# A change to a kernel

A Trainium2 kernel in raw Bass. Each change is traced through the code before it is run; then its result is given, and at the end why.

## The inputs

From the reference program:

~~~python
kernel_name = 'mk_conv_seq_d1_conv_nhwc192_r4_ff4c45'
~~~

The reference program's inputs, by name, type and shape:

~~~text
x: float32 [16, 56, 56, 48]
L0_conv_norm1_g: float32 [48]
L0_conv_norm1_b: float32 [48]
L0_conv_qkv_w: float32 [48, 144]
L0_conv_qkv_b: float32 [144]
L0_conv_rpb_table: float32 [169, 6]
L0_conv_proj_w: float32 [48, 48]
L0_conv_proj_b: float32 [48]
L0_conv_norm2_g: float32 [48]
L0_conv_norm2_b: float32 [48]
L0_conv_fc1_w: float32 [48, 192]
L0_conv_fc1_b: float32 [192]
L0_conv_fc2_w: float32 [192, 48]
L0_conv_fc2_b: float32 [48]
~~~

## The kernel

This version passes the check below. Parts that the changes do not touch are left out, as marked.

~~~python
import numpy as np
import concourse.bass as bass
from concourse import mybir
from contextlib import ExitStack
B, H, W, C = 16, 56, 56, 48
WS, SS, NH = 7, 3, 6
N = WS * WS
HD = C // NH
HID = 4 * C
NWX = W // WS
EPS = 1e-5
UW = 16
UNITS = B * (H // WS) * NWX // UW
EDGE = UNITS - UNITS // (H // WS)
TOK = UW * N
CH = 7
PT = TOK // CH
HALF = TOK // 2
PAIRS = UW // 2
G, HP = 2, 3
GP = 64
AP_ = GP + N
FULL = 128
# ... lines 24 to 29 stand in the diff
SX, SWT = 4096.0, 64.0
SQ = 16.0
SB = SQ * SQ
SM = 4096.0
SV = 64.0
SO = 256.0
LOGP = 8 * float(np.log(2.0))
WQ = 0
WK = FULL
WV = 2 * FULL
WF1 = WV + C
WF1B = WF1 + FULL
WP = WF1B + 2 * FULL
WCOLS = WP + C
HTOK = 4 * PT
GW = HTOK + FULL - PT
TLAG = 3
PLAG = 5
def exists(u):
    return not isinstance(u, int) or 0 <= u < UNITS
def done(u):
    return min(max(u + 1, 0), UNITS) if isinstance(u, int) else u + 1
def wait(engine, semaphore, value):
    if not (isinstance(value, int) and value <= 0):
        engine.wait_ge(semaphore, value)
def t_pair(t, slot):
    return (t - 1, slot - TLAG) if slot >= TLAG else (t - 2, slot - TLAG + PAIRS)
def v_pair(t, slot):
    return (t - 1, slot - PLAG) if slot >= PLAG else (t - 2, slot - PLAG + PAIRS)
def lin_at(t, k):
    if not isinstance(t, int):
        return 6 * t + 1 + k
    return (4 * done(t) + (min(k, 4) if exists(t + 1) else 0) + done(t - 4) + (1 if k > 4 and exists(t - 3) else 0)
            + done(t - 1) + (1 if k > 5 and exists(t) else 0))
def swin_block_kernel(nc, x, weights, gains, shifts, w2, b2, rpb, headrow_d, grow_d, maskt, ident, onescol, out):
    f32, f16 = mybir.dt.float32, mybir.dt.float16
    ALU, ACT, AX = mybir.AluOpType, mybir.ActivationFunctionType, mybir.AxisListType
    ctx = ExitStack()
    with ctx:
        def sb(name, shape, dt, within=ctx):
            return within.enter_context(nc.sbuf_tensor(name, shape, dt))
        def sem(name):
            return ctx.enter_context(nc.semaphore(name))
        xres = sb("xres", [PT, UNITS, CH * C], f32)
        nmean = sb("nmean", [PT, CH], f32)
        xc = [sb(f"xc{i}", [PT, CH, C], f32) for i in range(2)]
        sq = sb("sq", [PT, CH, C], f32)
        ssum = sb("ssum", [PT, CH], f32)
        sqsum = sb("sqsum", [PT, CH], f32)
        var = sb("var", [PT, CH], f32)
        rstd = sb("rstd", [PT, CH], f32)
        mhalf = sb("mhalf", [PT, CH], f32)
        xn = sb("xn", [PT, CH, C], f32)
        xtok = sb("xtok", [PT, CH, FULL], f16)
        wh = sb("wh", [HL, WCOLS], f16)
        wl = sb("wl", [HL, WCOLS], f16)
        w2h = sb("w2h", [128, 3, C], f16)
        w2l = sb("w2l", [128, 3, C], f16)
        b2t = sb("b2t", [PT, C], f32)
        idt = sb("idt", [FULL, FULL], f16)
        banks = [ctx.enter_context(nc.psum_tensor(f"bank{i}", [128, 512], f32)) for i in range(7)]
        psT = ctx.enter_context(nc.psum_tensor("psT", [128, 1024], f16))
        lin, sc, st, po = banks[0], banks[1:3], banks[3:5], banks[5:7]
        s_x = [sem(f"x_loaded{i}") for i in range(2)]
        s_const = sem("constants_loaded")
# ... lines 95 to 103 left out
        s_pow = sem("rstd_ready")
        s_xn = sem("normalized")
        s_xhi = sem("x_high_ready")
        s_xlo = sem("x_low_ready")
        s_xtp = sem("x_transposed")
        s_xT = sem("xT_ready")
        s_lin = sem("lin_full")
        s_linfree = sem("lin_free")
        s_high = sem("qk_high_ready")
# ... lines 113 to 119 stand in the diff
        s_mtp = sem("m_transposed")
        s_mT = sem("mT_ready")
        s_mrow = sem("m_rows_written")
        s_st = sem("tscores_full")
        s_exp = sem("probs_ready")
        s_pl = sem("probs_low_ready")
        s_pv = sem("pv_done")
        s_rsum = sem("rsum_ready")
# ... lines 128 to 130 left out
        s_otp = sem("o_transposed")
        s_OT = sem("OT_ready")
        s_pads = sem("mlp_pads_ready")
        s_h = sem("hidden_full")
        s_g = sem("gelu_ready")
        s_gl = sem("gelu_low_ready")
        s_x1b = sem("x1_with_bias")
# ... lines 138 to 144 stand in the diff
            nc.vector.tensor_reduce(ssum[:, :], x_of(u), AX.X, ALU.add).then_inc(s_sum, 1)
        def ln_mean(dve, n):
            dve.wait_ge(s_sum, n)
            nc.vector.tensor_scalar(nmean[:, :], ssum[:, :], -1.0 / C, None, ALU.mult).then_inc(s_mean, 1)
        def ln_centre(pool, u, par, n):
            wait(pool, s_xn, n - 2)
            pool.wait_ge(s_mean, n)
            nc.gpsimd.tensor_tensor(xc[par][:, :, :], x_of(u), nmean[:, :].unsqueeze(2).to_broadcast([PT, CH, C]),
                                    ALU.add).then_inc(s_xc, 1)
        def ln_square(act, par, n):
            wait(act, s_sqsum, n - 1)
            act.wait_ge(s_xc, n)
            nc.scalar.activation(sq[:, :, :], xc[par][:, :, :], ACT.Square).then_inc(s_sq, 1)
        def ln_sum_squares(dve, n):
            dve.wait_ge(s_sq, n)
            wait(dve, s_var, n - 1)
            nc.vector.tensor_reduce(sqsum[:, :], sq[:, :, :], AX.X, ALU.add).then_inc(s_sqsum, 1)
        def ln_variance(dve, n):
            dve.wait_ge(s_sqsum, n)
            nc.vector.tensor_scalar(var[:, :], sqsum[:, :], 1.0 / C, EPS, ALU.mult, ALU.add).then_inc(s_var, 1)
        def ln_rsqrt(pool, n):
            wait(pool, s_xn, n - 1)
            pool.wait_ge(s_var, n)
            nc.gpsimd.tensor_tensor(rstd[:, :], var[:, :], mhalf[:, :], ALU.pow).then_inc(s_pow, 1)
        def ln_scale(pool, par, n):
            wait(pool, s_xlo, n - 1)
            pool.wait_ge(s_pow, n + 1)
            nc.gpsimd.tensor_tensor(xn[:, :, :], xc[par][:, :, :], rstd[:, :].unsqueeze(2).to_broadcast([PT, CH, C]),
                                    ALU.mult).then_inc(s_xn, 1)
        def ln_high(act, n):
            act.wait_ge(s_xn, n)
            wait(act, s_xtp, n - 1)
            nc.scalar.activation(xtok[:, :, 0:C], xn[:, :, :], ACT.Copy, scale=SX).then_inc(s_xhi, 1)
        def ln_low(dve, n):
            dve.wait_ge(s_xhi, n)
            nc.vector.scalar_tensor_tensor(xtok[:, :, C:2 * C], xn[:, :, :], SX, xtok[:, :, 0:C],
                                           ALU.mult, ALU.subtract).then_inc(s_xlo, 1)
        def x_transposes(pe, n):
            pe.wait_ge(s_xlo, n)
            for c in range(CH):
                i = nc.tensor.transpose(psT[:, c * PT:(c + 1) * PT], xtok[:, c, :], idt[0:PT, 0:PT])
            i.then_inc(s_xtp, 1)
        actx = ExitStack()
        ctx.enter_context(actx)
# ... lines 189 to 194 stand in the diff
        rpb32 = sba("rpb32", [AP_, 2, COLS], f32)
        mask32 = sba("mask32", [AP_, 4, COLS], f32)
# ... lines 197 to 213 stand in the diff
        m16 = sba("m16", [AP_, FULL], f16)
        mT = sba("mT", [HP * UW, AP_], f16)
        p32 = [sba(f"p32_{i}", [AP_, 2, HP, N], f32) for i in range(4)]
        ph = [sba(f"ph{i}", [AP_, HP, 2, GP], f16) for i in range(4)]
        pl = [sba(f"pl{i}", [AP_, HP, 2, GP], f16) for i in range(4)]
        rsum = sba("rsum", [AP_, 2, 4 * HP * 2 * G], f32)
        on = sba("on", [AP_, PAIRS, C], f32)
        otok = sba("otok", [AP_, PAIRS, FULL], f16)
        OT = sba("OT", [HL, TOK + FULL - PT], f16)
        def v_src(w, g):
            return lin[w * GP:w * GP + N, 0:PAIRS * C].rearrange("p (a g d) -> p a g d", g=G, d=HD)[:, :, g, :]
        def v_dst(V, par, w, g):
            return V[par][g * GP:g * GP + N, w, :, :, g * CP:g * CP + HD].rearrange("p a h d -> p (a h) d")
# ... lines 227 to 242 left out
        def wrapped(u, late):
            return u >= EDGE if isinstance(u, int) else late
        block = actx.enter_context(nc.Block())
        @block.sync
        def _(sp):
            def load(u, par):
                wait(sp, s_x[par], 8 * (u - par))
# ... lines 250 to 271 stand in the diff
            nc.gpsimd.memset(mhalf[:, :], -0.5).then_inc(s_pow, 1)
            pool.wait_ge(s_pow, 1)
            def step(t, par, late):
                def low(u, p):
                    pool.wait_ge(s_exp, PAIRS * u + p + 1)
                    nc.gpsimd.tensor_tensor(pl[p % 4][:, :, :, 0:N].rearrange("p a w n -> p w a n"), p32[p % 4][:, :, :, :],
                                            ph[p % 4][:, :, :, 0:N].rearrange("p a w n -> p w a n"),
                                            ALU.subtract).then_inc(s_pl, 1)
                for s in range(PAIRS):
                    u, p = t_pair(t, s)
                    if exists(u):
                        low(u, p)
                    if exists(t + 2):
                        if s == 1:
                            ln_centre(pool, t + 2, par, t + 3)
                        if s == 3:
# ... lines 288 to 307 stand in the diff
        @block.scalar
# ... lines 309 to 319 stand in the diff
                    for w in range(2):
                        for g in range(G):
                            i = nc.scalar.activation(v_dst(Vh, par, w, g), v_src(w, g), ACT.Copy, scale=SV / (SX * SWT))
                    i.then_inc(s_vhigh, 1)
                def exp(u, p):
                    act.wait_ge(s_st, PAIRS * u + p + 1)
                    wait(act, s_pv, PAIRS * u + p - 3)
                    src = st[p % 2][0:AP_, 0:2 * COLS].rearrange("p (w a n) -> p w a n", w=2, n=N)
                    nc.scalar.activation(ph[p % 4][:, :, :, 0:N].rearrange("p a w n -> p w a n"), src, ACT.Exp,
                                         scale=1.0 / SB)
                    nc.scalar.activation(p32[p % 4][:, :, :, :], src, ACT.Exp, scale=1.0 / SB).then_inc(s_exp, 1)
                for s in range(PAIRS):
# ... lines 332 to 337 left out
                    u, p = t_pair(t, s)
                    if exists(u):
                        exp(u, p)
                    if exists(t - 3) and s == 1:
                        act.wait_ge(s_otp, done(t - 3))
                        nc.scalar.activation(OT[:, 0:TOK].rearrange("p (w n) -> p w n", n=N),
                                             psT[0:HL, :].rearrange("p (w n) -> p w n", n=GP)[:, :, 0:N],
# ... lines 345 to 355 stand in the diff
                    if exists(t + 2) and s == 7:
                        act.wait_ge(s_xtp, done(t + 2))
                        nc.scalar.activation(xT[par][:, :, 0:N], psT[0:HL, 0:TOK].rearrange("p (w n) -> p w n", n=N),
                                             ACT.Copy).then_inc(s_xT, 1)
            def prepare():
                act.wait_ge(s_prep, 1)
            attention_phase(act, step, prepare)
        @block.tensor
        def _(pe):
            pe.wait_ge(s_const, NCONST)
            nc.tensor.matmul(banks[0][0:HL, 0:WF1], shift[:, 0, :], w32[0:C, 0:WF1], start=True, stop=True).then_inc(s_prep_p, 1)
            nc.tensor.matmul(banks[1][0:HL, 0:WP - WF1], shift[:, 1, :], w32[0:C, WF1:WP], start=True, stop=True)\
              .then_inc(s_prep_p, 1)
            def step(t, par, late):
                def lin_free(k):
                    wait(pe, s_linfree, lin_at(t, k))
                def qk_piece(j):
                    col = (WK, WQ)[j // 2]
                    if j == 0:
                        pe.wait_ge(s_xT, done(t + 1))
                    lin_free(j)
                    tok = xT[1 - par][:, 8 * (j % 2):8 * (j % 2) + 8, 0:N]
                    nc.tensor.matmul(lin[:, 0:HALF], wh[:, col:col + FULL], tok, start=True, stop=False)
                    nc.tensor.matmul(lin[:, 0:HALF], wl[:, col:col + FULL], tok, start=False, stop=True).then_inc(s_lin, 1)
                def v_piece():
                    lin_free(5)
                    for p in range(PAIRS):
                        tok = xT[par][:, 2 * p:2 * p + 2, :].rearrange("p w n -> p (w n)")
                        dst = lin[:, p * C:(p + 1) * C]
                        nc.tensor.matmul(dst, tok, wh[:, WV:WV + C], start=True, stop=False)
                        i = nc.tensor.matmul(dst, tok, wl[:, WV:WV + C], start=False, stop=True)
                    i.then_inc(s_lin, 1)
                def bias_pair(bank, table, in_last_strip, p, start):
                    kind = 2 * in_last_strip
                    if p % 4 == 3:
                        src = table[:, kind:kind + 2, :]
                    else:
                        src = table[:, kind:kind + 1, :].to_broadcast([AP_, 2, COLS])
                    nc.tensor.matmul(bank[:, 0:2 * COLS].rearrange("p (w n) -> p w n", w=2), idt[0:AP_, :], src,
                                     start=start, stop=False, skip_group_check=True)
# ... lines 396 to 422 stand in the diff
                    if p == 0:
                        pe.wait_ge(s_linfree, lin_at(t, 0))
                    if p % 4 == 0:
                        wait(pe, s_norm, 2 * (u - 1) + p // 4 + 1)
                    for hp in range(HP):
                        at = (p % 4 * HP + hp) * 2 * G * CP
                        dst = po[p // 4][:, at:at + 2 * G * CP].rearrange("p (w n) -> p w n", w=2)
                        for k, (pr, v) in enumerate(((ph, Vh), (ph, Vl), (pl, Vh))):
                            i = nc.tensor.matmul(dst, pr[p % 4][:, hp, :, :].rearrange("p w n -> p (w n)"),
                                                 v[upar][:, :, p, hp, :], start=(k == 0), stop=(k == 2))
                    i.then_inc(s_pv, 1)
                for s in range(PAIRS):
# ... lines 435 to 437 left out
                    if s + 1 < PAIRS and exists(t):
                        scores(t, par, s + 1)
                    if s + 1 == PAIRS and exists(t + 1):
                        scores(t + 1, 1 - par, 0)
                    if exists(t - 1) and s == 0:
                        pe.wait_ge(s_m16, done(t - 1))
                        pe.wait_ge(s_xT, done(t + 1))
                        nc.tensor.transpose(psT[:, 0:AP_], m16[:, :], idt[0:AP_, 0:AP_]).then_inc(s_mtp, 1)
                    if exists(t - 3) and s == 1:
                        pe.wait_ge(s_olo, done(t - 3))
                        pe.wait_ge(s_mT, done(t - 1))
                        for k in range(PAIRS):
                            i = nc.tensor.transpose(psT[:, k * FULL:k * FULL + AP_], otok[:, k, :], idt[0:AP_, 0:AP_])
# ... lines 451 to 456 left out
                    if exists(t - 3) and s == 4:
                        pe.wait_ge(s_OT, done(t - 3))
                        lin_free(4)
                        for c in range(CH):
                            tok = OT[:, c * PT:c * PT + FULL]
                            dst = lin[:, c * C:(c + 1) * C]
                            nc.tensor.matmul(dst, tok, wh[:, WP:WP + C], start=True, stop=False)
                            i = nc.tensor.matmul(dst, tok, wl[:, WP:WP + C], start=False, stop=True)
# ... lines 465 to 467 left out
                    if exists(t + 2) and s == 7:
                        wait(pe, s_mT, done(t - 1))
                        wait(pe, s_OT, done(t - 3))
                        x_transposes(pe, t + 3)
            def prepare():
                pe.wait_ge(s_prep, 1)
            attention_phase(pe, step, prepare)
        @block.vector
        def _(dve):
            chain = [0]
            def link(i):
# ... lines 479 to 486 stand in the diff
            nc.vector.memset(xtok[:, :, HL:FULL], 0.0)
            nc.vector.memset(otok[:, :, 2 * C:HL], SO)
            nc.vector.memset(otok[:, :, HL:FULL], 0.0)
            nc.vector.memset(on[:, :, :], 0.0)
            nc.vector.memset(OT[:, TOK:TOK + FULL - PT], 0.0)
            for k in (*ph, *pl):
                nc.vector.memset(k[:, :, :, N:GP], 1.0)
            nc.vector.memset(m16[:, :], 0.0)
            flat = "p w n -> p (w n)"
# ... lines 496 to 511 stand in the diff
                    for w in range(2):
                        for g in range(G):
# ... lines 514 to 521 stand in the diff
                        wait(dve, s_m16, done(t - 1))
                    nc.vector.tensor_reduce(rowmax[:, 2 * p:2 * p + 2, :],
                                            sc[p % 2][0:AP_, 0:2 * COLS].rearrange("p (a n) -> p a n", n=N),
                                            AX.X, ALU.max).then_inc(s_max, 1)
                def invert_sums(b):
                    dve.wait_ge(s_pv, PAIRS * (t - 2) + 4 * b + 4)
                    sums = po[b][0:AP_, 0:4 * HP * 2 * G * CP].rearrange("p (a d) -> p a d", d=CP)[:, :, HD]
                    nc.vector.reciprocal(rsum[:, b, :], sums).then_inc(s_rsum, 1)
                def normalize(b):
                    dve.wait_ge(s_rsum, 2 * (t - 2) + b + 1)
                    for w in range(2):
                        r = slice(w * GP, w * GP + N)
                        o = po[b][r, 0:4 * HP * 2 * G * CP].rearrange("p (a w g d) -> p a w g d", w=2, g=G, d=CP)[:, :, w, :, :]
                        dst = on[r, 4 * b:4 * b + 4, :].rearrange("p a (h g d) -> p (a h) g d", g=G, d=HD)
                        rs = rsum[r, b, :].rearrange("p (a w g) -> p a w g", w=2, g=G)[:, :, w, :]
                        i = nc.vector.tensor_tensor(dst, o[:, :, :, 0:HD], rs.unsqueeze(3).to_broadcast([N, 4 * HP, G, HD]),
                                                    ALU.mult)
                    i.then_inc(s_norm, 1)
                for s in range(PAIRS):
# ... lines 541 to 547 left out
                    if exists(t):
                        rmax(s)
                    if exists(t + 2) and s == 0:
                        ln_mean(dve, t + 3)
                    if exists(t + 2) and s == 3:
                        ln_variance(dve, t + 3)
                    if exists(t + 1):
                        if s == 1 or s == 2:
# ... lines 556 to 571 stand in the diff
                        nc.vector.tensor_copy(mT[:, :], psT[0:HP * UW, 0:AP_]).then_inc(s_mT, 1)
                    if exists(t - 2) and s == 2:
                        normalize(0)
                    if exists(t - 3) and s == 5:
                        dve.wait_ge(s_lin, lin_at(t, 4) + 1)
                        y = lin[0:PT, 0:CH * C].rearrange("p (c n) -> p c n", n=C)
                        nc.vector.scalar_tensor_tensor(x_of(t - 3), y, 1.0 / (SO * SWT), x_of(t - 3),
# ... lines 579 to 591 stand in the diff
                        v_low()
                    if exists(t) and s == 7:
                        dve.wait_ge(s_max, PAIRS * done(t))
                        nc.vector.tensor_scalar(m16[:, 0:HP * UW].rearrange("p (a w) -> p a w", a=HP),
                                                rowmax[:, :, :].rearrange("p w a -> p a w"), -1.0 / SM, LOGP * SB / SM,
                                                ALU.mult, ALU.add).then_inc(s_m16, 1)
                    if exists(t - 2) and s == 7:
                        dve.wait_ge(s_ohi, done(t - 2))
                        nc.vector.tensor_tensor(otok[:, :, C:2 * C], on[:, :, :], otok[:, :, 0:C],
                                                ALU.subtract).then_inc(s_olo, 1)
            def prepare():
                dve.wait_ge(s_const, NCONST)
                dve.wait_ge(s_prep_p, 2)
                row = w32[2 * C:HL, :]
                link(nc.vector.tensor_tensor(row[:, 0:WF1], row[:, 0:WF1], banks[0][2 * C:HL, 0:WF1], ALU.add))
                link(nc.vector.tensor_tensor(row[:, WF1:WP], row[:, WF1:WP], banks[1][2 * C:HL, 0:WP - WF1], ALU.add))
# ... lines 608 to 616 stand in the diff
                for k, (hi, lo) in enumerate(((bs_h, None), (bt_h, bt_l))):
                    for a in range(4):
                        both = p32[a][:, 0, :, :].rearrange(f)
                        link(nc.vector.tensor_tensor(both, mask32[:, a, :], rpb32[:, k, :], ALU.add))
                        link(nc.vector.tensor_scalar(hi[:, a, :], both, SB, None, ALU.mult))
                        if lo is not None:
                            link(nc.vector.scalar_tensor_tensor(lo[:, a, :], both, SB, hi[:, a, :], ALU.mult, ALU.subtract))
                nc.vector.memset(rowmax[:, :, :], 0.0).then_inc(s_prep, 1)
            attention_phase(dve, step, prepare)
        actx.close()
        hT = [sb(f"hT{i}", [HL, TOK], f16) for i in range(2)]
        gel = sb("gel", [128, 3, HTOK], f32)
        gh = [sb(f"gh{i}", [128, 3, GW], f16) for i in range(2)]
        gl = [sb(f"gl{i}", [128, 3, GW], f16) for i in range(2)]
        ybuf = [sb(f"ybuf{i}", [PT, CH * C], f32) for i in range(2)]
# ... lines 632 to 639 left out
        block = ctx.enter_context(nc.Block())
        @block.sync
        def _(sp):
            def step(t, par):
                if exists(t - 1):
                    sp.wait_ge(s_yo, done(t - 1))
                    sp.dma_start(out[bass.ds(t - 1, 1), :, :].rearrange("u p n -> p (u n)"),
                                 ybuf[1 - par][:, :]).then_inc(s_store[1 - par], 16)
            mlp_phase(sp, step)
            for par in range(2):
                sp.wait_ge(s_store[par], 16 * UNITS // 2)
        @block.gpsimd
        def _(pool):
            def step(t, par):
# ... lines 654 to 659 left out
                if exists(t + 4):
                    nc.gpsimd.tensor_tensor(x_of(t + 4), x_of(t + 4), b2t[:, :].unsqueeze(1).to_broadcast([PT, CH, C]),
                                            ALU.add).then_inc(s_x1b, 1)
            mlp_phase(pool, step)
        @block.scalar
        def _(act):
            def step(t, par):
                def gelu(k):
                    act.wait_ge(s_h, 3 * t + k + 1)
                    wait(act, s_gl, 3 * (t - 1) + k + 1)
                    hb = banks[3 * par + k]
                    cols = HTOK if k == 0 else 3 * PT
                    if k == 0:
                        wait(act, s_y, t - 1)
                    for dst in (gh[par], gel):
                        i = nc.scalar.activation(dst[:, k, 0:cols], hb[:, 0:cols], ACT.Gelu, scale=1.0 / (SX * SWT))
                        if k == 2:
                            i = nc.scalar.activation(dst[0:64, k, cols:HTOK], hb[0:64, cols:HTOK], ACT.Gelu,
                                                     scale=1.0 / (SX * SWT))
# ... lines 679 to 686 left out
                if exists(t + 1):
                    act.wait_ge(s_xtp, n - 3)
                    nc.scalar.activation(hT[1 - par][:, :], psT[0:HL, 0:TOK], ACT.Copy).then_inc(s_xT, 1)
# ... lines 690 to 696 left out
        @block.tensor
        def _(pe):
            def step(t, par):
                if exists(t):
                    pe.wait_ge(s_xT, t + 1 + UNITS)
                    wait(pe, s_g, 3 * (t - 1))
                    for k in range(2):
                        lo, hi = (0, HTOK) if k == 0 else (HTOK, TOK)
                        dst = banks[3 * par + k][:, 0:hi - lo]
                        nc.tensor.matmul(dst, wh[:, WF1:WF1 + FULL], hT[par][:, lo:hi], start=True, stop=False)
                        nc.tensor.matmul(dst, wl[:, WF1:WF1 + FULL], hT[par][:, lo:hi], start=False, stop=True).then_inc(s_h, 1)
                    for k in range(2):
                        lo, hi = (0, HTOK) if k == 0 else (HTOK, TOK)
                        col = WF1B + k * FULL
                        for m, wt in enumerate((wh, wl)):
                            i = nc.tensor.matmul(banks[3 * par + 2][:, 0:hi - lo], wt[:, col:col + FULL], hT[par][:, lo:hi],
                                                 start=(k == 0 and m == 0), stop=(k == 1 and m == 1), skip_group_check=True)
                    i.then_inc(s_h, 1)
                if exists(t - 1):
                    pe.wait_ge(s_gl, 3 * t)
                    wait(pe, s_yo, t - 1)
                    for c in range(CH):
                        k, at = c // 4, (c % 4) * PT
                        dst = banks[6][:, c * C:(c + 1) * C]
                        terms = [(a[1 - par], r, wt, j) for r, j in ((k, 0), (2, 1 + k))
                                 for a, wt in ((gh, w2h), (gh, w2l), (gl, w2h))]
                        for m, (a, r, wt, j) in enumerate(terms):
                            i = nc.tensor.matmul(dst, a[:, r, at:at + FULL], wt[:, j, :], start=(m == 0), stop=(m == 5))
# ... lines 725 to 729 left out
        @block.vector
        def _(dve):
            nc.vector.memset(gel[64:128, 2, 3 * PT:HTOK], 0.0)
# ... lines 733 to 735 left out
            def step(t, par):
                def split(k):
                    dve.wait_ge(s_g, 3 * t + k + 1)
                    cols = 3 * PT if k == 1 else HTOK
                    nc.vector.tensor_tensor(gl[par][:, k, 0:cols], gel[:, k, 0:cols], gh[par][:, k, 0:cols],
                                            ALU.subtract).then_inc(s_gl, 1)
# ... lines 742 to 758 left out
                if exists(t - 1):
                    dve.wait_ge(s_y, done(t - 1))
                    dve.wait_ge(s_x1b, done(t - 1))
                    wait(dve, s_store[1 - par], 8 * (t - 1 - (1 - par)))
                    nc.vector.scalar_tensor_tensor(ybuf[1 - par][:, :].rearrange("p (c n) -> p c n", n=C),
                                                   banks[6][0:PT, 0:CH * C].rearrange("p (c n) -> p c n", n=C),
                                                   1.0 / SWT, x_of(t - 1), ALU.mult, ALU.add).then_inc(s_yo, 1)
            mlp_phase(dve, step)
def _windows(x):
    x = np.roll(x, (-SS, -SS), axis=(1, 2)).reshape(B, H // WS, WS, NWX, WS, C)
    x = x.transpose(1, 0, 3, 2, 4, 5).reshape(UNITS, CH, PT, C)
    return np.ascontiguousarray(x.transpose(0, 2, 1, 3)).reshape(UNITS, PT, CH * C)
def _image(y):
    y = y.reshape(UNITS, PT, CH, C).transpose(0, 2, 1, 3).reshape(H // WS, B, NWX, WS, WS, C)
    y = y.transpose(1, 0, 3, 2, 4, 5).reshape(B, H, W, C)
    return np.ascontiguousarray(np.roll(y, (SS, SS), axis=(1, 2)))
def _weights(qkv_w, qkv_b, proj_w, proj_b, fc1_w, fc1_b):
# ... lines 776 to 778 left out
    w = np.zeros((HL, WCOLS), np.float32)
    for k, at in enumerate((WQ, WK)):
        cols = qkv[:, k * C:(k + 1) * C].reshape(HL, HP, G, HD)
        for quadrant in range(4):
            c = at + quadrant * KQ
            w[:, c:c + KD] = cols[:, :, quadrant % 2, :].reshape(HL, KD)
    w[2 * C, WK + MROW:WK + MROW + G] = SM / SQ
    w[:, WV:WV + C] = qkv[:, 2 * C:3 * C]
# ... lines 787 to 789 left out
    w[:, WF1B + FULL + 64:WF1B + 2 * FULL] = fc1[:, 128:HID]
    w[:, WP:WP + C] = stack(proj_w, proj_b)
    return w
def _position_bias(table):
    i = np.arange(N)
    r, c = i // WS, i % WS
    at = (r[:, None] - r[None, :] + WS - 1) * (2 * WS - 1) + (c[:, None] - c[None, :] + WS - 1)
    out = np.zeros((AP_, 2, HP, N), np.float32)
    for g in range(G):
        for hp in range(HP):
            m = table[:, 2 * hp + g][at]
            out[g * GP:g * GP + N, 0, hp] = m
            out[g * GP:g * GP + N, 1, hp] = m.T
    return out.reshape(AP_, 2, COLS)
def _window_mask():
    out = np.zeros((AP_, 4, HP, N), np.float32)
    i = np.arange(N)
    for kind in range(4):
        row = (i // WS >= WS - SS) if kind // 2 else np.zeros(N, bool)
        col = (i % WS >= WS - SS) if kind % 2 else np.zeros(N, bool)
        region = 2 * row + col
        m = np.where(region[:, None] != region[None, :], -100.0, 0.0)
        for g in range(G):
            out[g * GP:g * GP + N, kind] = m[:, None, :]
    return out.reshape(AP_, 4, COLS)
def kernel(**inputs):
# ... lines 816 to 818 left out
    shifts = np.zeros((C, 2, HL), np.float32)
    shifts[:, 0, 2 * C] = p["norm1_b"]
    shifts[:, 1, 2 * C] = p["norm2_b"]
    gains = np.stack([np.concatenate([p[k]] * 2) for k in ("norm1_g", "norm2_g")], axis=1)
    headrow = np.zeros((FULL, HP), np.float32)
    grow = np.zeros((FULL, G), np.float32)
    for quadrant in range(4):
        for hp in range(HP):
# ... lines 827 to 830 left out
    w2 = np.zeros((128, 3, C), np.float32)
# ... lines 832 to 834 left out
    onescol = np.zeros((2, AP_, 2, PAIRS, HP, G, CP), np.float16)
# ... lines 836 to 858 left out
~~~

## The check

Each version is built for the chip and then run in the instruction-level simulator with its race detector on. The run must end, and the outputs must be finite and agree with the reference within bounds. A version can fail by a data race, a semaphore race, a deadlock, NaN or inf, wrong values, a read of memory that it has not written, or a refusal by the build. The simulator fills memory that was never written with NaN and refuses most reads of bytes that still belong to an earlier tile.

## Change 1, to the kernel above

~~~diff
--- before.py
+++ after.py
@@ -24,6 +24,10 @@
 KQ = 32
 KD = HP * HD
 MROW = KQ + KD
+HEADS = HP * G
+LOW = 66
+ROWS = LOW + HD * HEADS
+TROW = ROWS
 HL = 2 * C + 1
 COLS = HP * N
 CP = HD + 1
@@ -113,7 +117,9 @@
         s_vhigh = sem("v_high_ready")
         s_sb = sem("score_operands_ready")
         s_tb = sem("tscore_operands_ready")
-        s_qbh = sem("q_low_blocks_ready")
+        s_qg = sem("q_blocks_ready")
+        s_kg = sem("k_blocks_ready")
+        s_vz = sem("v_blocks_cleared")
         s_s = sem("scores_full")
         s_max = sem("rowmax_ready")
         s_m16 = sem("m16_ready")
@@ -138,7 +144,7 @@
         s_y = sem("y_full")
         s_yo = sem("y_ready")
         s_store = [sem(f"stored{i}") for i in range(2)]
-        NCONST = 16 * 14
+        NCONST = 16 * 10
         def x_of(u):
             return xres[:, bass.ds(u, 1), :].rearrange("p u (c n) -> p (u c) n", n=C)
         def ln_sum(dve, u):
@@ -189,6 +195,7 @@
         def sba(name, shape, dt):
             return sb(name, shape, dt, actx)
         w32 = sba("w32", [HL, WCOLS], f32)
+        wqk = sba("wqk", [HL, 2, FULL], f32)
         gain = sba("gain", [2 * C, 2], f32)
         shift = sba("shift", [C, 2, HL], f32)
         w2f = sba("w2f", [128, 3, C], f32)
@@ -197,17 +204,16 @@
         bs_h = sba("bs_h", [AP_, 4, COLS], f16)
         bt_h = sba("bt_h", [AP_, 4, COLS], f16)
         bt_l = sba("bt_l", [AP_, 4, COLS], f16)
-        headrow = sba("headrow", [FULL, HP], f32)
+        lorow = sba("lorow", [FULL, 1], f32)
         grow = sba("grow", [FULL, G], f32)
         xT = [sba(f"xT{i}", [HL, UW, GP], f16) for i in range(2)]
-        QA = [sba(f"QA{i}", [FULL, UW, N], f16) for i in range(2)]
-        KA = [sba(f"KA{i}", [FULL, UW, N], f16) for i in range(2)]
-        QB = [sba(f"QB{i}", [FULL, UW, N], f16) for i in range(2)]
+        QAB = [sba(f"QAB{i}", [FULL, 2, UW, GP], f16) for i in range(2)]
+        KA = [sba(f"KA{i}", [FULL, UW, GP], f16) for i in range(2)]
+        KM = sba("KM", [FULL, UW, N], f16)
         QAg = [sba(f"QAg{i}", [FULL, UW, G, GP], f16) for i in range(2)]
-        KAh = [sba(f"KAh{i}", [FULL, HP, UW, N], f16) for i in range(2)]
+        KAh = [sba(f"KAh{i}", [FULL, HP, UW, GP], f16) for i in range(2)]
         KAg = [sba(f"KAg{i}", [FULL, UW, G, GP], f16) for i in range(2)]
-        QAh = [sba(f"QAh{i}", [FULL, HP, UW, N], f16) for i in range(2)]
-        QBh = [sba(f"QBh{i}", [FULL, HP, UW, N], f16) for i in range(2)]
+        Qh = [sba(f"Qh{i}", [FULL, 2, HP, UW, GP], f16) for i in range(2)]
         Vh = [sba(f"Vh{i}", [AP_, 2, PAIRS, HP, G * CP], f16) for i in range(2)]
         Vl = [sba(f"Vl{i}", [AP_, 2, PAIRS, HP, G * CP], f16) for i in range(2)]
         rowmax = sba("rowmax", [AP_, UW, HP], f32)
@@ -250,22 +256,32 @@
                 sp.dma_start(xres[:, bass.ds(u, 1), :], x[bass.ds(u, 1), :, :].rearrange("u p n -> p u n")).then_inc(s_x[par], 16)
             for u in range(2):
                 load(u, u % 2)
-            for dst, src in ((w32, weights), (gain, gains), (shift, shifts), (w2f, w2), (b2t, b2), (rpb32, rpb),
-                             (mask32, maskt), (idt, ident), (headrow, headrow_d), (grow, grow_d), (Vh[0], onescol[0]),
-                             (Vh[1], onescol[0]), (Vl[0], onescol[1]), (Vl[1], onescol[1])):
-                sp.dma_start(dst[:], src).then_inc(s_const, 16)
+            for dst, src in ((w32, weights), (gain, gains), (shift, shifts), (idt, ident),  (w2f, w2), (b2t, b2),
+                             (rpb32[0:PT], rpb[0:PT]), (rpb32[PT:AP_], rpb[PT:AP_]),
+                             (mask32[0:PT], maskt[0:PT]), (mask32[PT:AP_], maskt[PT:AP_])):
+                sp.dma_start(dst[:] if dst in (w32, gain, shift, idt, w2f, b2t) else dst, src).then_inc(s_const, 16)
             load(2, 0)
             def step(t, par, late):
+                new = 1 - par
                 if exists(t + 5) and not late:
                     load(t + 5, 1 - par)
                 if isinstance(t, int) and t == EDGE + 1:
                     load(t + 6, par)
                 if exists(t - 1):
                     sp.wait_ge(s_mT, done(t - 1))
-                    sp.wait_ge(s_qbh, done(t - 1))
                     for g in range(G):
-                        sp.dma_start(QBh[1 - par][MROW + g:MROW + g + 1, :, :, :].rearrange("o a w n -> o (a w) n"),
+                        sp.dma_start(Qh[new][TROW + g:TROW + g + 1, 1, :, :, 0:N].rearrange("o a w n -> o (a w) n"),
                                      mT[:, g * GP:g * GP + N]).then_inc(s_mrow, 16)
+                if exists(t + 1):
+                    sp.wait_ge(s_linfree, lin_at(t, 1) + 1)
+                    for hp in range(HP):
+                        sp.dma_start(KAh[new][hp:ROWS:HP, hp, :, :], KA[new][hp:ROWS:HP, :, :]).then_inc(s_sb, 16)
+                if exists(t):
+                    wait(sp, s_st, PAIRS * done(t - 2))
+                    if not exists(t + 1):
+                        sp.wait_ge(s_linfree, lin_at(t - 1, 3) + 1)
+                    for hp in range(HP):
+                        sp.dma_start(Qh[par][hp:ROWS:HP, :, hp, :, :], QAB[par][hp:ROWS:HP, :, :, :]).then_inc(s_tb, 16)
             attention_phase(sp, step, None)
         @block.gpsimd
         def _(pool):
@@ -288,20 +304,6 @@
                             ln_rsqrt(pool, t + 3)
                         if s == 4:
                             ln_scale(pool, par, t + 3)
-                    if exists(t) and s >= 5:
-                        hp = s - 5
-                        dst, src = QBh[par][:, hp, :, :], QB[par]
-                        lo = 0
-                        if hp == 0:
-                            pool.wait_ge(s_linfree, lin_at(t, 0))
-                            nc.gpsimd.tensor_tensor(dst[:, 0, :], src[:, 0, :], headrow[:, 0:1].to_broadcast([FULL, N]),
-                                                    ALU.mult)
-                            lo = 1
-                        i = nc.gpsimd.tensor_scalar(dst[:, lo:UW, :].rearrange("p w n -> p (w n)"),
-                                                    src[:, lo:UW, :].rearrange("p w n -> p (w n)"),
-                                                    headrow[:, hp:hp + 1], 1.0, ALU.mult, ALU.mult)
-                        if hp == HP - 1:
-                            i.then_inc(s_qbh, 1)
             def prepare():
                 pool.wait_ge(s_prep, 1)
             attention_phase(pool, step, prepare)
@@ -309,11 +311,19 @@
         def _(act):
             def step(t, par, late):
                 def qk_high(j):
-                    dst = (KA, QA)[j // 2][1 - par][:, 8 * (j % 2):8 * (j % 2) + 8, :].rearrange("p w n -> p (w n)")
+                    new, piece = 1 - par, slice(8 * (j % 2), 8 * (j % 2) + 8)
+                    src = lin[:, 0:HALF].rearrange("p (w n) -> p w n", n=N)
                     act.wait_ge(s_lin, lin_at(t, j) + 1)
-                    if j == 0:
-                        wait(act, s_tb, 4 * done(t - 1))
-                    nc.scalar.activation(dst, lin[:, 0:HALF], ACT.Copy, scale=SQ / (SX * SWT)).then_inc(s_high, 1)
+                    if j < 2:
+                        wait(act, s_linfree, lin_at(t - 1, j) + 1 if exists(t) else 0)
+                        nc.scalar.activation(KM[:, piece, :], src, ACT.Copy, scale=lorow[:, 0:1]).then_inc(s_high, 1)
+                    else:
+                        if j == 2:
+                            wait(act, s_qg, done(t))
+                            wait(act, s_tb, 16 * HP * done(t - 1))
+                            wait(act, s_sb, 16 * HP * done(t - 1))
+                        nc.scalar.activation(QAB[new][:, 0, piece, 0:N], src, ACT.Copy,
+                                             scale=SQ / (SX * SWT)).then_inc(s_high, 1)
                 def v_high():
                     act.wait_ge(s_lin, lin_at(t, 5) + 1)
                     wait(act, s_pv, PAIRS * done(t - 2))
@@ -345,11 +355,6 @@
                                              ACT.Copy).then_inc(s_OT, 1)
                     if exists(t + 2) and s == 2:
                         ln_square(act, par, t + 3)
-                    if exists(t) and s in (3, 4):
-                        if s == 3:
-                            wait(act, s_st, PAIRS * done(t - 2))
-                        nc.scalar.activation(QAh[par][:, s - 2, :, :], QA[par][:, :, :], ACT.Copy,
-                                             scale=headrow[:, s - 2:s - 1]).then_inc(s_tb, 1)
                     if exists(t - 2) and s == 6:
                         act.wait_ge(s_norm, 2 * done(t - 2))
                         nc.scalar.activation(otok[:, :, 0:C], on[:, :, :], ACT.Copy).then_inc(s_ohi, 1)
@@ -396,27 +401,29 @@
                 def scores(u, upar, p):
                     bank = sc[p % 2]
                     if p == 0:
-                        pe.wait_ge(s_sb, done(u))
+                        pe.wait_ge(s_sb, 16 * HP * done(u))
+                        pe.wait_ge(s_qg, done(u))
                     wait(pe, s_max, PAIRS * u + p - 1)
                     bias_pair(bank, bs_h, wrapped(u, late), p, True)
                     for w in range(2):
                         i = nc.tensor.matmul(bank[:, w * COLS:(w + 1) * COLS],
                                              QAg[upar][:, 2 * p + w, :, :].rearrange("p g n -> p (g n)"),
-                                             KAh[upar][:, :, 2 * p + w, :], start=False, stop=True, skip_group_check=True)
+                                             KAh[upar][:, :, 2 * p + w, 0:N], start=False, stop=True, skip_group_check=True)
                     i.then_inc(s_s, 1)
                 def t_scores(u, upar, p):
                     bank = st[p % 2]
                     if p == 0:
-                        pe.wait_ge(s_tb, 4 * done(u))
+                        pe.wait_ge(s_tb, 16 * HP * done(u))
+                        pe.wait_ge(s_kg, done(u))
                         pe.wait_ge(s_mrow, 16 * G * done(u))
                     wait(pe, s_exp, PAIRS * u + p - 1)
                     bias_pair(bank, bt_h, wrapped(u, late), p, True)
                     bias_pair(bank, bt_l, wrapped(u, late), p, False)
                     for w in range(2):
-                        for q in (QAh, QBh):
+                        for level in range(2):
                             i = nc.tensor.matmul(bank[:, w * COLS:(w + 1) * COLS],
                                                  KAg[upar][:, 2 * p + w, :, :].rearrange("p g n -> p (g n)"),
-                                                 q[upar][:, :, 2 * p + w, :], start=False, stop=True, skip_group_check=True)
+                                                 Qh[upar][:, level, :, 2 * p + w, 0:N], start=False, stop=True, skip_group_check=True)
                     i.then_inc(s_st, 1)
                 def pv(u, upar, p):
                     pe.wait_ge(s_pl, PAIRS * u + p + 1)
@@ -479,8 +486,19 @@
                 chain[0] += 1
                 i.then_inc(s_link, 1)
                 dve.wait_ge(s_link, chain[0])
-            for k in (*QAg, *KAg):
+            for k in (*QAB, *QAg, *KAh, *KAg):
                 nc.vector.memset(k[:, :, :, :], 0.0)
+            for k in KA:
+                nc.vector.memset(k[:, :, :], 0.0)
+            for k in Qh:
+                nc.vector.memset(k[:, :, :, :, :], 0.0)
+            for k in (*Vh, *Vl):
+                i = nc.vector.memset(k[:, :, :, :, :], 0.0)
+            i.then_inc(s_vz, 1)
+            dve.wait_ge(s_vz, 1)
+            for k in Vh:
+                for g in range(G):
+                    nc.vector.memset(k[g * GP:g * GP + N, :, :, :, g * CP + HD], SV / SO)
             for k in xT:
                 nc.vector.memset(k[:, :, :], 0.0)
             nc.vector.memset(xtok[:, :, 2 * C:HL], SX)
@@ -496,16 +514,21 @@
             def step(t, par, late):
                 new = 1 - par
                 def k_low(j):
+                    piece = slice(8 * j, 8 * j + 8)
                     dve.wait_ge(s_high, 4 * done(t) + j + 1)
-                    part = KA[new][GP:FULL, 8 * j:8 * j + 8, :].rearrange(flat)
-                    nc.vector.scalar_tensor_tensor(part, lin[GP:FULL, 0:HALF], SQ / (SX * SWT), part,
-                                                   ALU.mult, ALU.subtract).then_inc(s_linfree, 1)
+                    if j == 0:
+                        wait(dve, s_kg, done(t - 1))
+                        wait(dve, s_tb, 16 * HP * done(t - 1))
+                        wait(dve, s_sb, 16 * HP * done(t - 1))
+                    nc.vector.scalar_tensor_tensor(KA[new][:, piece, 0:N], lin[:, 0:HALF].rearrange("p (w n) -> p w n", n=N),
+                                                   SQ / (SX * SWT), KM[:, piece, :], ALU.mult,
+                                                   ALU.subtract).then_inc(s_linfree, 1)
                 def q_low(j):
+                    piece = slice(8 * j, 8 * j + 8)
                     dve.wait_ge(s_high, 4 * done(t) + j + 3)
-                    if j == 0:
-                        wait(dve, s_qbh, done(t - 1))
-                    nc.vector.scalar_tensor_tensor(QB[new][:, 8 * j:8 * j + 8, :].rearrange(flat), lin[:, 0:HALF],
-                                                   SQ / (SX * SWT), QA[new][:, 8 * j:8 * j + 8, :].rearrange(flat),
+                    nc.vector.scalar_tensor_tensor(QAB[new][:, 1, piece, 0:N],
+                                                   lin[:, 0:HALF].rearrange("p (w n) -> p w n", n=N),
+                                                   SQ / (SX * SWT), QAB[new][:, 0, piece, 0:N],
                                                    ALU.mult, ALU.subtract).then_inc(s_linfree, 1)
                 def v_low():
                     dve.wait_ge(s_vhigh, done(t))
@@ -514,8 +537,8 @@
                             i = nc.vector.scalar_tensor_tensor(v_dst(Vl, par, w, g), v_src(w, g), SV / (SX * SWT),
                                                                v_dst(Vh, par, w, g), ALU.mult, ALU.subtract)
                     i.then_inc(s_linfree, 1)
-                def blocks(dst, src, rows, k):
-                    return nc.vector.tensor_scalar(dst, src[:, :, :], rows[:, k:k + 1], None, ALU.mult)
+                def block(dst, src, g):
+                    return nc.vector.tensor_scalar(dst[:, :, g, 0:N + 1], src[:, :, 0:N + 1], grow[:, g:g + 1], None, ALU.mult)
                 def rmax(p):
                     dve.wait_ge(s_s, PAIRS * t + p + 1)
                     if p == 0:
@@ -556,16 +579,12 @@
                             k_low(s - 1)
                         if s == 3 or s == 4:
                             q_low(s - 3)
-                        if s == 3:
-                            dve.wait_ge(s_linfree, lin_at(t, 1) + 1)
-                            for hp in (0, 1):
-                                blocks(KAh[new][:, hp, :, :], KA[new], headrow, hp)
                         if s == 4:
-                            blocks(KAh[new][:, 2, :, :], KA[new], headrow, 2)
+                            wait(dve, s_s, PAIRS * done(t - 1))
                             dve.wait_ge(s_high, 4 * done(t + 1))
                             for g in range(G):
-                                i = blocks(QAg[new][:, :, g, 0:N], QA[new], grow, g)
-                            i.then_inc(s_sb, 1)
+                                i = block(QAg[new], QAB[new][:, 0], g)
+                            i.then_inc(s_qg, 1)
                     if exists(t - 1) and s == 0:
                         dve.wait_ge(s_mtp, done(t - 1))
                         wait(dve, s_mrow, 16 * G * done(t - 2))
@@ -579,13 +598,12 @@
                                                        ALU.mult, ALU.add).then_inc(s_linfree, 1)
                     if exists(t) and s == 5:
                         wait(dve, s_st, PAIRS * done(t - 2))
+                        dve.wait_ge(s_linfree, lin_at(t - 1, 1) + 1)
                         for g in range(G):
-                            i = blocks(KAg[par][:, :, g, 0:N], KA[par], grow, g)
-                        i.then_inc(s_tb, 1)
+                            i = block(KAg[par], KA[par], g)
+                        i.then_inc(s_kg, 1)
                     if exists(t - 2) and s == 6:
                         normalize(1)
-                    if exists(t) and s == 6:
-                        blocks(QAh[par][:, 0, :, :], QA[par], headrow, 0).then_inc(s_tb, 1)
                     if exists(t + 2) and s == 7:
                         ln_low(dve, t + 3)
                     if exists(t) and s == 7:
@@ -608,9 +626,26 @@
                 link(nc.vector.tensor_scalar(w32[0:2 * C, 0:WF1], w32[0:2 * C, 0:WF1], gain[:, 0:1], None, ALU.mult))
                 link(nc.vector.tensor_scalar(w32[0:2 * C, WF1:WP], w32[0:2 * C, WF1:WP], gain[:, 1:2], None, ALU.mult))
                 link(nc.vector.tensor_scalar(w32[:, WQ:WQ + FULL], w32[:, WQ:WQ + FULL], float(HD ** -0.5), None, ALU.mult))
-                link(nc.vector.tensor_scalar(wh[:, :], w32[:, :], SWT, None, ALU.mult))
-                link(nc.vector.scalar_tensor_tensor(wl[:, :], w32[:, :], SWT, wh[:, :], ALU.mult, ALU.subtract))
+                link(nc.vector.memset(wqk[:, :, :], 0.0))
+                link(nc.vector.memset(wqk[2 * C:HL, 1, TROW:TROW + G], SM / SQ))
+                for j in range(HEADS):
+                    at = j % G * KQ + j % HP * HD
+                    for half in range(2):
+                        first = half * LOW + j
+                        i = nc.vector.tensor_copy(wqk[:, :, first:first + HEADS * (HD - 1) + 1:HEADS],
+                                                  w32[:, WQ:WV].rearrange("p (a n) -> p a n", a=2)[:, :, at:at + HD])
+                link(i)
+                link(nc.vector.tensor_scalar(wh[:, WQ:WV], wqk[:, :, :].rearrange("p a n -> p (a n)"), SWT, None, ALU.mult))
+                link(nc.vector.scalar_tensor_tensor(wl[:, WQ:WV], wqk[:, :, :].rearrange("p a n -> p (a n)"), SWT, wh[:, WQ:WV],
+                                                    ALU.mult, ALU.subtract))
+                link(nc.vector.tensor_scalar(wh[:, WV:WCOLS], w32[:, WV:WCOLS], SWT, None, ALU.mult))
+                link(nc.vector.scalar_tensor_tensor(wl[:, WV:WCOLS], w32[:, WV:WCOLS], SWT, wh[:, WV:WCOLS],
+                                                    ALU.mult, ALU.subtract))
                 link(nc.vector.tensor_scalar(w2h[:, :, :], w2f[:, :, :], SWT, None, ALU.mult))
+                link(nc.vector.tensor_reduce(lorow[:, :], idt[:, LOW:ROWS], AX.X, ALU.add))
+                link(nc.vector.tensor_scalar(lorow[:, :], lorow[:, :], SQ / (SX * SWT), None, ALU.mult))
+                for g in range(G):
+                    nc.vector.tensor_reduce(grow[:, g:g + 1], idt[:, g:FULL:G], AX.X, ALU.add)
                 f = "p a n -> p (a n)"
                 link(nc.vector.scalar_tensor_tensor(w2l[:, :, :].rearrange(f), w2f[:, :, :].rearrange(f), SWT,
                                                     w2h[:, :, :].rearrange(f), ALU.mult, ALU.subtract))
~~~

### Trace

1. The hunks, in order.
- Constants HEADS=6, LOW=66, ROWS=114, TROW=114.
- Semaphores: s_qbh goes; s_qg, s_kg and s_vz arrive. NCONST becomes 16*10.
- SBUF: wqk, lorow, QAB, KM and Qh arrive; headrow, QA, QB, QAh and QBh go; KA and KAh widen from N=49 to GP=64.
- SP: ten constant loads, m rows into Qh, KAh by DMA on s_sb, Qh by DMA on s_tb.
- Pool: the QBh block goes.
- ACT: qk_high writes KM or QAB; the QAh block goes.
- PE: waits are rescaled to 16*HP=48 per unit, and operands are renamed.
- DVE: new memsets, k_low/q_low, block, KAg at s=5, and weight permutation in prepare.

2. Space. Common tensors: xres 86016, xc 2688, sq 1344, xn 1344, xtok 1792, wh+wl 2944 (WCOLS=736), w2h+w2l 576, b2t 192, idt 256 and six small ones 168 give 97320 bytes. For the attention phase, w32 through mask32 come to 8856 with wqk, and the bias tables to 3528. QAB 8192, KA 4096, KM 1568, QAg and KAg 16384, KAh 12288 and Qh 24576 follow. V is 6912, xT 4096, and the rest about 17100. That totals about 107600, and about 204900 with the common part. The Trainium skill's SBUF page gives about 208 KiB usable, 212992 bytes. It fits by roughly 8 KB.

3. Is the permutation consistent? `first = half * LOW + j`, stride 6, eight elements: row 6d+j, repeated at 66+6d+j. The source `j % G * KQ + j % HP * HD` makes head (hp=j%3, g=j%2). Since 66 is a multiple of 6, row%3 is hp and row%2 is g in both halves. The last index is 66+5+42=113 < ROWS. Rows 114 and 115 give g=0 and 1. `hp:ROWS:HP` has 38 rows and stops before 114, so the m rows survive. `grow` sums `idt[:, g:FULL:G]`, an indicator of row%2==g. Consistent.

4. Values. `lorow` is the scale on rows 66..113 and 0 elsewhere, so KM is fp16(K) there and 0 above. KA = scaled lin - KM gives K high in rows 0..47, the remainder in 66..113, and SM in 114..115. QAB level 0 holds Q high in both halves, and level 1 the remainder. The two t_scores levels cover high and low; the m rows lie in level 1 only, with level 0 zero from the memset. Vh's ones column is SV/SO=0.25, which makes `on` scale by SO, as `otok`'s SO needs. Values close.

5. Are all bytes written before being read? QAB, KA, KAh, Qh and V are memset whole by DVE. `block` reads column 49, which is zero from the memset. lorow is finished before s_prep, on which ACT waits. grow is written on DVE, with linked instructions before its first use. NCONST counts 3+1+2+2+2=10 loads. `s_vz` orders the V clear before the 0.25 stores. Closed.

6. Operands. Matmul K=128 with `KAh[..., 0:N]` is [128,3,49]; the moving width is 147. The partition strides of 3 occur only in DMAs, in dim 0. Scale by `lorow[:, 0:1]` is a [P,1] f32 operand for ACT. The memset at partition 96 covers one partition. No illegal operand appears.

7. KM reuse: ACT waits `lin_at(t - 1, j) + 1`, the previous k_low. Closed by that line.

8. KAh[new] for unit t+1 overwrites what scores(t-1) read. SP waits for linfree of k_low(1) at step t; earlier on DVE, rmax(t-1,7) waited for s_s. Closed. KA[new] overwrite: k_low waits s_kg and s_sb. QAB overwrite: ACT waits s_qg and s_tb; DVE waits s_tb. Qh rows below 114: SP waits `s_st, PAIRS * done(t - 2)`. M rows: s_mT follows the PE transpose at step t s=0, behind t_scores(t-3,7) at step t-1 slot 2; TensorE matmuls complete in program order. KAg: waits s_st. All closed.

9. Deadlock? SP step t waits for k_low at DVE s=2, then for t_scores(t-2,7) at PE slot 2. The m rows for t-1 are issued before both, ahead of t_scores(t-1,0) at slot 3. KAh for t+1 is needed at slot 7. DVE k_low(0) needs Qh DMAs of t-1, issued in SP step t-1. No cycle.

10. Can waits on s_sb be met by other increments? The DMA page warns that two DMAs in flight on one semaphore can fill one another's count. Unit t+1's KAh DMAs are issued after k_low at step t, behind rmax(t,0), which follows scores(t,0), which waited for s_sb 48(t+1). All earlier ones are complete. Closed.

11. The same for s_tb. Trip t=0: three DMAs give 48. Trip t=1: k_low(0) waits 48 before the linfree value on which SP waits, so unit 1's DMAs follow unit 0's completion. Trip t=30: k_low waits 48*30=1440, then SP issues unit 30's. Ordered.

12. Last trip, t=63: `exists(t+1)` is false, so no k_low runs and the linfree wait for step 63 is absent. SP instead waits on `s_mT` 63, `s_st` 8*done(61)=496 and `lin_at(t - 1, 3) + 1`. Does any of them follow completion of unit 62's Qh DMAs? s_st 496 is t_scores(61,7), PE slot 2 of step 63, which needed only s_tb 48*62=2976. The linfree value is q_low at step 62; DVE and ACT waited there for 48*done(61)=2976. s_mT comes from the m16 transpose at PE slot 0. The first wait for 3024 is t_scores(62,0), slot 3 of step 63, later than everything SP waited on.

13. So SP may issue unit 63's three Qh DMAs while unit 62's are not known complete. PE's `pe.wait_ge(s_tb, 16 * HP * done(u))` with value 3024 can then be met by unit 63's increments. The DMA page says completion is not FIFO per issuing engine, so the shared SP queue does not close it. The kernel's own `wait(sp, s_x[par], 8 * (u - par))` keeps this discipline for loads. The left-out lines near PE's slots are untouched by the change, and an old s_tb threshold there would not supply 3024.

14. Weighing: layout, values, space and data order hold. The one open fault is a semaphore race on s_tb at the last unit, a matter of ordering rather than of likely timing, since unit 62's copies start about a step earlier. A detector that treats one queue's DMAs as ordered would let it through. The forecast is a semaphore race, with a pass the main alternative.

Verdict before the run: it fails with a semaphore race (chance of passing: 42 in 100).

### Result

The version failed with a semaphore race.

~~~text
SemaphoreRace: SP (I-285) increments semaphore 123:tscore_operands_ready from 3024 to 3040 and is not ordered after PE (I-4489)'s wait for it >= 3024, which can be met by SP (I-277) (incremented it to 2992), SP (I-278) (incremented it to 3008), SP (I-279) (incremented it to 3024) and also by SP (I-278) (incremented it to 3008), SP (I-279) (incremented it to 3024) and this update: on hardware the wait may pass after either.
~~~

## Trying a fix

Steps 12 and 13 found this. SP (I-277) to SP (I-279) are unit 62's three `Qh` copies, reaching 3024; SP (I-285) is unit 63's first, reaching 3040; PE (I-4489) is the wait in `t_scores(62, ..., 0)`. This repair orders unit 63's copies after 3024.

~~~diff
--- before.py
+++ after.py
@@ -281,4 +281,5 @@
                     if not exists(t + 1):
                         sp.wait_ge(s_linfree, lin_at(t - 1, 3) + 1)
+                        sp.wait_ge(s_tb, 16 * HP * done(t - 1))
                     for hp in range(HP):
                         sp.dma_start(Qh[par][hp:ROWS:HP, :, hp, :, :], QAB[par][hp:ROWS:HP, :, :, :]).then_inc(s_tb, 16)
~~~

At t=63 the new wait asks for 48*63=3024, so unit 63's increments follow all those that PE's wait counts. Unit 62's copies are issued in SP step 62, so no cycle forms. Earlier units keep the order that `k_low(0)` gives, and `s_sb` is ordered through `scores(t, 0)` and `rmax(0)`. The remaining risk is a value error or a fault in the last trips that the stop at this message hid. Chance of passing: 84 in 100.

The patched version passed the check.

The pass confirms that nothing else in the run stood behind this message; the patched version was not run on a chip. The added line cures the fault: SP observes unit 62's full count before it issues unit 63's copies, so those increments come after all that PE's wait counts. It gives up only the possible overlap of the two units' copies on the last trip.

## Why change 1 failed

The rule, from the Trainium skill's page on DMA: where two DMA batches in flight share one semaphore, later increments can fill an earlier batch's count. Among such DMA batches, an increment that a wait did not count is safe only when ordered after the wait or after the increments counted.

Before the change, `s_tb` counted ACT and DVE instructions, four a unit. On earlier trips of the changed kernel, `k_low(0)` waits for the previous unit's count before SP issues more.

On a chip this wait can pass early too. The slowest dimension, 38 rows, gives k=2 by the page, so 14 of each copy's 16 increments land at once. If unit 62's copies were still in flight, PE could pass this wait (not run).

The trace in hindsight. The forecast was right. Step 12 decided it: the full count of unit 62 is first awaited at `t_scores(62,0)`, later than everything SP waits for at t=63. Step 13 draws the consequence that the message prints. The deciding arithmetic holds: 38 rows in step 3, 1440 in step 11, 2976, 496 and 3024 in step 12.

Step 14's doubt is settled: for this wait, this checker does not take the increments of one queue's copies as ordered. Step 13 named the left-out lines near PE's slots but did not rest its verdict on them; the place of `t_scores` in the slot loop, used in steps 8, 9 and 12, does rest on left-out lines, and the message agrees with it. The trace named no second fault, and the patched version met none.

To carry over. When DMA batches of successive units share a counting semaphore, check at every trip, and above all at the last, where a skipped stage can drop its wait, that the later batch's increments are ordered after the wait on the earlier batch or after the increments which that wait counts.
